# A change to a kernel

A Trainium2 kernel in Tile for eight cores. Each change is traced through the code before it is run; then its result is given, and at the end why.

## The inputs

From the reference program:

~~~python
kernel_name = 'mk_xattn_ffn_d1_seqx_r4_78718a'
~~~

The reference program's inputs, by name, type and shape, before any split over the cores:

~~~text
x: bfloat16 [4, 512, 512]
ctx_512: bfloat16 [4, 512, 128]
L0_xattn_W0: bfloat16 [8, 128, 64]
L0_xattn_a_self0: bfloat16 [8, 64]
L0_xattn_a_neigh0: bfloat16 [8, 64]
L0_xattn_b0: bfloat16 [8, 64]
L0_xattn_W1: bfloat16 [8, 512, 64]
L0_xattn_a_self1: bfloat16 [8, 64]
L0_xattn_a_neigh1: bfloat16 [8, 64]
L0_xattn_b1: bfloat16 [8, 64]
L0_ffn_gate_w: bfloat16 [64, 512]
L0_ffn_gate_up_proj: bfloat16 [64, 512, 384]
L0_ffn_down_proj: bfloat16 [64, 192, 512]
L0_ffn_shared_gate_w: bfloat16 [384, 512]
L0_ffn_shared_up_w: bfloat16 [384, 512]
L0_ffn_shared_down_w: bfloat16 [512, 384]
~~~

## The kernel

This version passes the check below.

~~~python
import ml_dtypes
import numpy as np
import concourse.bass as bass
import concourse.tile as tile
from concourse import mybir
from concourse.libnrt import PhysicalAddress, get_dma_mask_from_physical
from concourse.kernels.custom_comms.operand import DstId, remote_transfer
from concourse.kernels.custom_comms.mesh import (
    tile_mesh_reducescatter_device,
    tile_mesh_allgather_device,
)
from concourse.kernels.custom_comms.subchip_allgather import plan
BF, F32, U32 = mybir.dt.bfloat16, mybir.dt.float32, mybir.dt.uint32
ACT, ALU, AX = mybir.ActivationFunctionType, mybir.AluOpType, mybir.AxisListType
GROUPS = [list(range(8))]
P = 128
HI = 8 * 65
FT = HI + 8 * 64
XW = FT + 16
def input_shard_spec():
    all8 = ("core_a", "core_b", "hbm")
    ab = ("core_a", "core_b")
    return {
        "x": (ab, "hbm", None),
        "ctx_512": (ab, None, None),
        "L0_ffn_gate_up_proj": (all8, None, None),
        "L0_ffn_down_proj": (all8, None, None),
    }
def _consts():
    c = np.zeros((P, 8 + 1 + 128 + 1), np.float32)
    k = np.arange(P)
    e, ch = k // 16, k % 16
    c[:, 0:8] = e[:, None] == np.arange(8)[None, :]
    c[:, 8] = ch * 128 - 4096
    c[:, 9:137] = np.arange(128)[None, :]
    c[:, 137] = k
    b = np.zeros((P, 2, P), ml_dtypes.bfloat16)
    b[:, 0] = np.eye(P)
    b[:, 1] = (e[:, None] == e[None, :]) & (ch[:, None] < ch[None, :])
    s = np.zeros((16, 8, P), ml_dtypes.bfloat16)
    for h in range(8):
        s[h, h] = s[8 + h, h] = 1
    return c, b, s
def kernel(tc: tile.TileContext, ins: dict, outs: list) -> None:
    nc = tc.nc
    x, ctx = ins["x"], ins["ctx_512"]
    out = outs[0]
    W = {k[3:]: v for k, v in ins.items() if k.startswith("L0_")}
    xg = nc.dram_tensor("xg_all", [2048, 512], BF, kind="Internal")
    rt = nc.dram_tensor("rt_all", [8, 2048], F32, kind="Internal")
    partial = nc.dram_tensor("partial_sum", [2048 + P, 512], BF, kind="Internal")
    ctab, cbf, csel = (nc.inline_tensor(v, name=n) for v, n in zip(_consts(), ("ctab", "cbf", "csel")))
    with (
        tc.sbuf_pool(name="const", bufs=1) as cp,
        tc.sbuf_pool(name="work", bufs=2) as wp,
        tc.sbuf_pool(name="att", bufs=3) as ap_,
        tc.psum_pool(name="ps", bufs=1) as pp,
    ):
        half = nc.sync.partition_id() % 2
        own_off = nc.sync.snap(half * 256)
        par_off = nc.sync.snap(256 - half * 256)
        def psum(name, tag="mm", shape=(P, 512), dt=F32):
            bufs = {"mm": 1, "mg": 1}.get(tag, 2)
            return pp.tile(list(shape), dt, name=name, tag=tag, bufs=bufs)
        bc = {}
        w0 = cp.tile([P, 8, 64], BF, name="w0")
        nc.scalar.dma_start(out=w0[:], in_=W["xattn_W0"].rearrange("h f o -> f h o"))
        def load_bc(q, n):
            t = cp.tile([P, 512], BF, name="bc_" + n)
            q.dma_start(out=t[:], in_=W["xattn_" + n].rearrange("h o -> (h o)").partition_broadcast(P))
            bc[n] = t
        def load_row(q, n):
            t = cp.tile([1, 512], BF, name="row_" + n)
            q.dma_start(out=t[:], in_=W["xattn_" + n].rearrange("h o -> (h o)").unsqueeze(0))
            bc[n] = t
        cbt = cp.tile([P, 2, P], BF, name="cbt")
        idb, ltb = cbt[:, 0], cbt[:, 1]
        load_bc(nc.scalar, "a_neigh0")
        nc.gpsimd.dma_start(out=cbt[:], in_=cbf[:])
        load_bc(nc.scalar, "a_self0")
        ctxr = cp.tile([P, 2, 2, 128], BF, name="ctxr")
        nc.sync.dma_start(
            out=ctxr[:, 0], in_=ctx[0, bass.ds(own_off, 256), :].rearrange("(p j) f -> p j f", j=2))
        nc.sync.dma_start(
            out=ctxr[:, 1], in_=ctx[0, bass.ds(par_off, 256), :].rearrange("(p j) f -> p j f", j=2))
        xm = cp.tile([P, 2, 2, 256], BF, name="xm")
        xv = x[0].rearrange("(p j) f -> p j f", j=2)
        nc.sync.dma_start(out=xm[:, :, 0], in_=xv[:, :, bass.ds(own_off, 256)])
        nc.sync.dma_start(out=xm[:, :, 1], in_=xv[:, :, bass.ds(par_off, 256)])
        load_row(nc.sync, "b0")
        load_bc(nc.gpsimd, "a_neigh1")
        load_bc(nc.gpsimd, "a_self1")
        xc = cp.tile([P, 2, 512], BF, name="xc")
        nc.sync.dma_start(out=xc[:], in_=xv)
        w1 = cp.tile([P, 4, 8, 64], BF, name="w1")
        for c in range(4):
            nc.sync.dma_start(
                out=w1[:, c], in_=W["xattn_W1"][:, c * P:(c + 1) * P, :].rearrange("h p o -> p h o"))
        load_row(nc.sync, "b1")
        sel = cp.tile([16, 8, P], BF, name="sel")
        nc.sync.dma_start(out=sel[:], in_=csel[:])
        ct = cp.tile([P, 138], F32, name="ct")
        nc.sync.dma_start(out=ct[:], in_=ctab[:])
        gw = cp.tile([64, 512], BF, name="gw")
        nc.sync.dma_start(out=gw[:], in_=W["ffn_gate_w"][:, :])
        sgu = cp.tile([P, 2, 3, 512], BF, name="sgu")
        nc.sync.dma_start(out=sgu[:, 0], in_=W["ffn_shared_gate_w"].rearrange("(c p) f -> p c f", p=P))
        nc.sync.dma_start(out=sgu[:, 1], in_=W["ffn_shared_up_w"].rearrange("(c p) f -> p c f", p=P))
        sd = cp.tile([P, 4, 384], BF, name="sd")
        nc.sync.dma_start(out=sd[:], in_=W["ffn_shared_down_w"].rearrange("(c p) f -> p c f", p=P))
        zt = cp.tile([P, 512], BF, name="zt")
        nc.gpsimd.memset(zt[:], 0.0)
        nc.sync.dma_start(out=partial[:, :].rearrange("(p r) f -> p r f", p=P),
                          in_=zt[:].unsqueeze(1).to_broadcast([P, 17, 512]))
        wgu = cp.tile([P, 8, 4, 384], BF, name="wgu")
        wdn = cp.tile([96, 8, 2, 512], BF, name="wdn")
        for e in range(0, 8, 2):
            nc.sync.dma_start(
                out=wgu[:, e:e + 2],
                in_=W["ffn_gate_up_proj"][e:e + 2].rearrange("e (c p) f -> p e c f", p=P))
        for e in range(0, 8, 4):
            nc.sync.dma_start(
                out=wdn[:, e:e + 4],
                in_=W["ffn_down_proj"][e:e + 4].rearrange("e (c p) f -> p e c f", p=96))
        mhalf = cp.tile([P, 2], F32, name="mhalf")
        nc.gpsimd.memset(mhalf[:], -0.5)
        onesr = cp.tile([1, P], BF, name="onesr")
        nc.gpsimd.memset(onesr[:], 1.0)
        f0 = cp.tile([P, 4, FT], BF, name="f0", tag="f0gx")
        xo = cp.tile([P, 2, XW], BF, name="xo")
        xp = cp.tile([P, 2, XW], BF, name="xp")
        nc.gpsimd.memset(f0[:, :, 0:HI].rearrange("p c (h w) -> p c h w", h=8)[:, :, :, 64:65], 1.0)
        nc.gpsimd.memset(xo[:, :, 0:HI].rearrange("p c (h w) -> p c h w", h=8)[:, :, :, 64:65], 1.0)
        def rstd(out, var):
            ve = wp.tile([P, 1], F32, name="ve")
            nc.vector.tensor_scalar(out=ve[:], in0=var, scalar1=1e-5, scalar2=None, op0=ALU.add)
            nc.gpsimd.tensor_tensor(out=out, in0=ve[:], in1=mhalf[:, 0:1], op=ALU.pow)
        def transposes(dst, srcs, eng=None):
            pt = psum("pt", "pt", (P, 4, P), BF)
            m = srcs[0].shape[0]
            for i, s in enumerate(srcs):
                nc.tensor.transpose(pt[:, i, 0:m], s, idb[0:m, 0:m])
            src = pt[:, 0:len(srcs), 0:m]
            if len(dst.shape) == 4:
                src = src.rearrange("p (c q) m -> p c q m", c=dst.shape[1])
            (eng or nc.vector).tensor_copy(out=dst, in_=src)
        def wa_of(wa, wt, c, i, n, eng):
            tmp = wp.tile([P, 8, 64], F32, name="watmp")
            eng.tensor_tensor(out=tmp[:], in0=wt, in1=bc[n][:].rearrange("p (h o) -> p h o", h=8), op=ALU.mult)
            with nc.allow_low_precision("scores"):
                nc.vector.tensor_reduce(out=wa[:, c, i * 8:i * 8 + 8], in_=tmp[:], axis=AX.X, op=ALU.add)
        wa0 = cp.tile([P, 1, 16], BF, name="wa0")
        wa_of(wa0, w0[:], 0, 1, "a_neigh0", nc.vector)
        wa_of(wa0, w0[:], 0, 0, "a_self0", nc.vector)
        ctxT = cp.tile([P, 4, P], BF, name="ctxT")
        transposes(ctxT[:], [ctxr[:, c // 2, c % 2] for c in range(4)])
        ctxTn = ctxT[:].rearrange("f (a j) m -> f a m j", a=2)
        sn0 = cp.tile([P, 2, 8], F32, name="sn0")
        ps = psum("s0", "mm", (P, 128))
        for j in range(2):
            nc.tensor.matmul(ps[:, 8 * j:8 * j + 8], ctxT[:, j], wa0[:, 0, 0:8], start=True, stop=True)
        nc.vector.tensor_scalar(out=sn0[:].rearrange("p j h -> p (j h)"), in0=ps[:, 0:16], scalar1=-0.8,
                                scalar2=None, op0=ALU.mult)
        M = cp.tile([P, 2, 512], F32, name="M")
        M3 = cp.tile([P, 2, 3, 512], BF, name="M3")
        for j in range(2):
            xmj = xm[:, j].rearrange("p a m -> p (a m)")
            st = wp.tile([P, 6], F32, name="bnst")
            nc.vector.bn_stats(out=st[:], in_=xmj)
            mv = wp.tile([P, 2], F32, name="mv")
            nc.vector.bn_aggr(out=mv[:], in_=st[:])
            rs = wp.tile([P, 1], F32, name="rs")
            rstd(rs[:], mv[:, 1:2])
            nc.vector.tensor_scalar(out=M[:, j], in0=xmj, scalar1=mv[:, 0:1], scalar2=rs[:],
                                    op0=ALU.subtract, op1=ALU.mult)
            nc.vector.tensor_scalar(out=M[:, j], in0=M[:, j], scalar1=1.0, scalar2=1e10,
                                    op0=ALU.subtract, op1=ALU.mult)
        def split_M(j):
            t = wp.tile([P, 512], F32, name="mt")
            nc.scalar.copy(out=M3[:, j, 0], in_=M[:, j])
            nc.vector.tensor_tensor(out=t[:], in0=M[:, j], in1=M3[:, j, 0], op=ALU.subtract)
            nc.scalar.copy(out=M3[:, j, 1], in_=t[:])
            nc.vector.tensor_tensor(out=M3[:, j, 2], in0=t[:], in1=M3[:, j, 1], op=ALU.subtract)
        def split_feat(dst, mms, bias):
            ps = psum("feat")
            for i, (l, r) in enumerate(mms):
                nc.tensor.matmul(ps[:], l, r, start=(i == 0), stop=False)
            nc.tensor.matmul(ps[:], onesr[:], bias, start=False, stop=True)
            pv = ps[:].rearrange("p (h o) -> p h o", h=8)
            hi = dst[:, 0:HI].rearrange("p (h w) -> p h w", h=8)[:, :, 0:64]
            lo = dst[:, HI:FT].rearrange("p (h w) -> p h w", h=8)
            nc.scalar.copy(out=hi, in_=pv)
            nc.vector.tensor_tensor(out=lo, in0=pv, in1=hi, op=ALU.subtract)
        ON_POOL = (0, 2, 4, 6)
        G = cp.tile([P, 4, 512], F32, name="G", tag="big")
        def head_scores(g_mm, sn, j, h):
            r = ap_.tile([P, 512], F32, name="r")
            if h in ON_POOL:
                gh = G[:, ON_POOL.index(h)]
                if j == 0:
                    gb = psum("gb", "gb")
                    g_mm(gb, h, True)
                    nc.vector.tensor_copy(out=gh, in_=gb[:])
                nc.scalar.activation(out=r[:], in_=gh, func=ACT.Relu, bias=sn[:, j, h:h + 1], scale=-0.8)
                mg = ap_.tile([P, 512], F32, name="mgs", bufs=2)
                nc.gpsimd.tensor_tensor(out=mg[:], in0=M[:, j], in1=gh, op=ALU.add)
            else:
                gb = psum("gb", "gb")
                g_mm(gb, h, True)
                nc.scalar.activation(out=r[:], in_=gb[:], func=ACT.Relu, bias=sn[:, j, h:h + 1], scale=-0.8)
                mg = psum("mg", "mg")
                for k in range(3):
                    nc.tensor.matmul(mg[:], idb, M3[:, j, k], start=(k == 0), stop=False)
                g_mm(mg, h, False)
            ne = ap_.tile([P, 512], F32, name="ne", bufs=2)
            nm = ap_.tile([P, 1], F32, name="nm")
            nc.vector.tensor_tensor_reduce(out=ne[:], in0=r[:], in1=mg[:], scale=-1.0, scalar=3.0e38,
                                           op0=ALU.add, op1=ALU.min, accum_out=nm[:])
            return ne, nm
        def attention(g_mm, sn, feats, j, post):
            for hh in range(2):
                o = psum("o", "o", (P, 4, 65))
                for h4 in range(4):
                    h = hh * 4 + h4
                    ne, nm = head_scores(g_mm, sn, j, h)
                    pr = ap_.tile([P, 512], BF, name="pr")
                    nc.scalar.activation(out=pr[:], in_=ne[:], func=ACT.Exp, bias=nm[:], scale=-1.0)
                    prv = pr[:].rearrange("p (a m j) -> p a j m", a=2, j=2)
                    prT = ap_.tile([P, 4, P], BF, name="prT")
                    transposes(prT[:], [prv[:, c // 2, c % 2] for c in range(4)])
                    for c in range(4):
                        f = feats[c]
                        nc.tensor.matmul(o[:, h4, 0:65], prT[:, c], f[:, h * 65:h * 65 + 65],
                                         start=(c == 0), stop=False)
                        nc.tensor.matmul(o[:, h4, 0:64], prT[:, c], f[:, HI + h * 64:HI + h * 64 + 64],
                                         start=False, stop=(c == 3))
                ri = wp.tile([P, 4, 1], F32, name="ri")
                nc.vector.reciprocal(out=ri[:], in_=o[:, :, 64:65])
                t = wp.tile([P, 4, 64], F32, name="elt")
                nc.vector.tensor_tensor(out=t[:], in0=o[:, :, 0:64], in1=ri[:].to_broadcast([P, 4, 64]),
                                        op=ALU.mult)
                ex = wp.tile([P, 4, 64], F32, name="elx")
                nc.scalar.activation(out=ex[:], in_=t[:], func=ACT.Exp)
                nc.vector.tensor_scalar(out=ex[:], in0=ex[:], scalar1=1.0, scalar2=1.0, op0=ALU.min,
                                        op1=ALU.subtract)
                hv = wp.tile([P, 256], F32, name="hv")
                nc.vector.scalar_tensor_tensor(
                    out=hv[:], in0=t[:].rearrange("p h o -> p (h o)"), scalar=0.0,
                    in1=ex[:].rearrange("p h o -> p (h o)"), op0=ALU.max, op1=ALU.add)
                post(j, hh, hv)
        def g_mm0(ps, h, first):
            nc.tensor.matmul(ps[:].rearrange("p (a m j) -> p a m j", a=2, j=2),
                             wa0[:, 0, 8 + h:9 + h].to_broadcast([P, P]), ctxTn, start=first, stop=True)
        for c in range(4):
            split_feat(f0[:, c],
                       [(ctxT[:, c], w0[:].rearrange("p h o -> p (h o)"))], bc["b0"][:])
        split_M(0)
        wa1 = cp.tile([P, 4, 16], BF, name="wa1")
        hT = cp.tile([P, 4, 2, 2, P], BF, name="hT", tag="hlT")
        sn1 = cp.tile([P, 2, 8], F32, name="sn1")
        def split_T(dT, src, hl, j, hh):
            cols = slice(hh * 256, hh * 256 + 256)
            nc.scalar.copy(out=hl[:, 0, cols], in_=src)
            nc.vector.tensor_tensor(out=hl[:, 1, cols], in0=src, in1=hl[:, 0, cols], op=ALU.subtract)
            transposes(dT[:, 2 * hh:2 * hh + 2, :, j], [hl[:, q, (2 * hh + c) * P:(2 * hh + c + 1) * P] for c in range(2) for q in range(2)])
        hls = {}
        def post0(j, hh, hv):
            if hh == 0:
                hls[j] = wp.tile([P, 2, 512], BF, name="hl")
            split_T(hT, hv[:], hls[j], j, hh)
            if hh == 0:
                if j == 0:
                    for c in range(4):
                        wa_of(wa1, w1[:, c], c, 0, "a_self1", nc.gpsimd)
                        wa_of(wa1, w1[:, c], c, 1, "a_neigh1", nc.gpsimd)
                return
            split_feat(xo[:, j, 0:FT],
                       [(hT[:, c, q, j], w1[:, c].rearrange("p h o -> p (h o)"))
                        for c in (2, 3, 0, 1) for q in range(2)], bc["b1"][:])
            pg = psum("pg", "mm", (P, 128))
            for c in range(4):
                nc.tensor.matmul(pg[:, 0:16], hT[:, c, 0, j], wa1[:, c], start=(c == 0), stop=(c == 3))
            nc.vector.tensor_scalar(out=sn1[:, j], in0=pg[:, 0:8], scalar1=-0.8, scalar2=None, op0=ALU.mult)
            nc.vector.tensor_copy(out=xo[:, j, FT:FT + 8], in_=pg[:, 8:16])
            nc.vector.tensor_tensor(out=xo[:, j, FT + 8:FT + 16], in0=pg[:, 8:16],
                                    in1=xo[:, j, FT:FT + 8], op=ALU.subtract)
        f0s = [f0[:, c] for c in range(4)]
        attention(g_mm0, sn0, f0s, 0, post0)
        split_M(1)
        attention(g_mm0, sn0, f0s, 1, post0)
        gwT = cp.tile([P, 4, 64], BF, name="gwT")
        transposes(gwT[:], [gw[:, c * P:(c + 1) * P] for c in range(4)], nc.any)
        sguT = cp.tile([P, 2, 3, 4, P], BF, name="sguT")
        for g in range(2):
            for s in range(3):
                transposes(sguT[:, g, s], [sgu[:, g, s, c * P:(c + 1) * P] for c in range(4)], nc.any)
        sdT = cp.tile([P, 3, 4, P], BF, name="sdT")
        for s in range(3):
            transposes(sdT[:, s], [sd[:, c, s * P:(s + 1) * P] for c in range(4)], nc.any)
        with tc.collective(replica_groups=GROUPS, shared_outs=[xp[:]], sems=2) as cc:
            passed = cc.remote_sem_update_broadcast(cc.sems[1]).ins
            for arm in tc.SwitchCoreId([mybir.EngineType.Pool], n=128):
                mine = plan(2, 0)[arm.pa.phys]
                dst = [w.dst for w in mine.writes if w.dst != arm.pa.phys][0]
                pa = PhysicalAddress.from_phys(dst)
                cc.remote_dma_fused([remote_transfer(
                    dst_ids=[DstId(rid=pa.rid, pnc=pa.pnc)],
                    dma_engine_mask=get_dma_mask_from_physical(arm.pa.phys, dst),
                    remote_sem=cc.sems[0].sem, src=xo[:], dst=xp[:])])
            n_eng = bin(get_dma_mask_from_physical(0, [w.dst for w in plan(2, 0)[0].writes if w.dst != 0][0])).count("1")
            cc.wait_inc(cc.sems[0], n_eng, acquire=[xp[:]])
            cc.wait_inc(cc.sems[1], passed.remote_sem_inc(), acquire=[xp[:]])
        f1 = [xo[:, 0], xo[:, 1], xp[:, 0], xp[:, 1]]
        g1 = cp.tile([16, 2, P, 2], BF, name="g1")
        for a in range(2):
            pt = psum("pt", "pt", (P, 4, P), BF)
            for j in range(2):
                nc.tensor.transpose(pt[0:16, j], f1[2 * a + j][:, FT:FT + 16], idb)
            nc.vector.tensor_copy(out=g1[:, a].rearrange("k m j -> k j m"), in_=pt[0:16, 0:2])
        def g_mm1(ps, h, first):
            nc.tensor.matmul(ps[:], sel[:, h], g1[:].rearrange("k a m j -> k (a m j)"), start=first, stop=True)
        x2 = cp.tile([P, 2, 512], F32, name="x2")
        xnb = cp.tile([P, 2, 512], BF, name="xnb")
        xnT = cp.tile([P, 4, 2, 2, P], BF, name="xnT", tag="hlT")
        st1 = cp.tile([P, 2, 2, 6], F32, name="st1")
        vT = cp.tile([64, P, 2], F32, name="vT")
        def post1(j, hh, hv):
            cols = slice(hh * 256, hh * 256 + 256)
            nc.vector.tensor_tensor(out=x2[:, j, cols], in0=hv[:], in1=xc[:, j, cols], op=ALU.add)
            nc.vector.bn_stats(out=st1[:, j, hh], in_=x2[:, j, cols])
            if hh == 0:
                return
            mv = wp.tile([P, 2], F32, name="mv")
            nc.vector.bn_aggr(out=mv[:], in_=st1[:, j])
            rs = wp.tile([P, 1], F32, name="rs")
            rstd(rs[:], mv[:, 1:2])
            xn = wp.tile([P, 512], F32, name="xn", bufs=1)
            hl = wp.tile([P, 2, 512], BF, name="hl")
            for q in range(2):
                c2 = slice(q * 256, q * 256 + 256)
                nc.vector.tensor_scalar(out=xn[:, c2], in0=x2[:, j, c2], scalar1=mv[:, 0:1], scalar2=rs[:],
                                        op0=ALU.subtract, op1=ALU.mult)
                split_T(xnT, xn[:, c2], hl, j, q)
            nc.gpsimd.tensor_copy(out=xnb[:, j], in_=hl[:, 0])
            ps = psum("logit", "mm", (P, 128))
            for c in range(4):
                for q in range(2):
                    nc.tensor.matmul(ps[:, 0:64], xnT[:, c, q, j], gwT[:, c],
                                     start=(c == 0 and q == 0), stop=(c == 3 and q == 1))
            nmx = wp.tile([P, 1], F32, name="nmx")
            nc.vector.tensor_reduce(out=nmx[:], in_=ps[:, 0:64], axis=AX.X, op=ALU.max, negate=True)
            sm = wp.tile([P, 1], F32, name="gsm")
            ex = wp.tile([P, 64], F32, name="gex")
            nc.scalar.activation(out=ex[:], in_=ps[:, 0:64], func=ACT.Exp, bias=nmx[:], scale=1.0,
                                 accum_out=sm[:])
            nc.vector.reciprocal(out=sm[:], in_=sm[:])
            nc.vector.tensor_scalar(out=ex[:], in0=ex[:], scalar1=sm[:], scalar2=None, op0=ALU.mult)
            t8 = wp.tile([P, 8], F32, name="t8")
            nc.vector.max(out=t8[:], in_=ex[:])
            gt = wp.tile([P, 64], F32, name="ggt")
            cnt = wp.tile([P, 1], F32, name="gcnt")
            nc.vector.tensor_scalar(out=gt[:], in0=ex[:], scalar1=t8[:, 5:6], scalar2=0.0, op0=ALU.is_gt,
                                    op1=ALU.add, accum_out=cnt[:])
            eq = wp.tile([P, 64], F32, name="geq")
            nc.vector.tensor_scalar(out=eq[:], in0=ex[:], scalar1=t8[:, 5:6], scalar2=None, op0=ALU.is_equal)
            pf = wp.tile([P, 64], F32, name="gpf")
            nc.vector.tensor_tensor_scan(out=pf[:], data0=eq[:], data1=eq[:], initial=cnt[:], op0=ALU.add,
                                         op1=ALU.bypass)
            nc.vector.scalar_tensor_tensor(out=eq[:], in0=pf[:], scalar=6.5, in1=eq[:], op0=ALU.is_lt, op1=ALU.mult)
            nc.vector.tensor_tensor(out=gt[:], in0=gt[:], in1=eq[:], op=ALU.add)
            val = wp.tile([P, 64], F32, name="gval")
            vb16 = wp.tile([P, 64], BF, name="gvb")
            nc.vector.scalar_tensor_tensor(out=val[:], in0=ex[:], scalar=1.0, in1=gt[:], op0=ALU.add,
                                           op1=ALU.mult)
            nc.vector.tensor_scalar(out=vb16[:], in0=val[:], scalar1=1.0, scalar2=None, op0=ALU.subtract)
            pt = psum("pt", "pt", (P, 4, P), BF)
            nc.tensor.transpose(pt[0:64, 0], vb16[:], idb)
            nc.vector.tensor_copy(out=vT[:, :, j], in_=pt[0:64, 0])
        attention(g_mm1, sn1, f1, 0, post1)
        attention(g_mm1, sn1, f1, 1, post1)
        xg_v = xg[:, :].rearrange("(q j) f -> q (j f)", j=2)
        with tc.collective(replica_groups=GROUPS, shared_outs=[rt[:, :], xg[:, :]], sems=2) as cc:
            n0 = cc.remote_dma_broadcast_einops(
                rt[:, :], vT[:].rearrange("e p j -> e (p j)"), remote_sem=cc.sems[0],
                rearrange="R (S e) t -> S e (R t)")
            n1 = cc.remote_dma_broadcast_einops(
                xg_v, xnb[:].rearrange("p j f -> p (j f)"), remote_sem=cc.sems[1],
                repeat="R p f -> S (R p) f")
            cc.wait_inc(cc.sems[0], n0, acquire=[rt[:, :]])
            cc.wait_inc(cc.sems[1], n1, acquire=[xg[:, :]])
        hid = cp.tile([P, 3, 2, P], BF, name="shid")
        for s in range(3):
            ps = psum("mm2", "gb")
            for g in range(2):
                for c in range(4):
                    nc.tensor.matmul(ps[:, g * 256:(g + 1) * 256], sguT[:, g, s, c],
                                     xnT[:, c, 0].rearrange("p j m -> p (j m)"), start=(c == 0), stop=(c == 3))
            th = wp.tile([P, 256], F32, name="sth")
            nc.scalar.activation(out=th[:], in_=ps[:, 0:256], func=ACT.Tanh, scale=0.5)
            nc.vector.scalar_tensor_tensor(out=th[:], in0=th[:], scalar=1.0, in1=ps[:, 0:256], op0=ALU.add,
                                           op1=ALU.mult)
            nc.vector.tensor_tensor(out=hid[:, s].rearrange("p j m -> p (j m)"), in0=th[:], in1=ps[:, 256:512],
                                    op=ALU.mult)
        base = cp.tile([P, 2, 512], F32, name="base")
        for j in range(2):
            ps = psum("mm2", "gb")
            for s in range(3):
                nc.tensor.matmul(ps[:], hid[:, s, j], sdT[:, s].rearrange("p c m -> p (c m)"),
                                 start=(s == 0), stop=(s == 2))
            nc.vector.scalar_tensor_tensor(out=base[:, j], in0=ps[:], scalar=0.5, in1=x2[:, j], op0=ALU.mult,
                                           op1=ALU.add)
        va = cp.tile([P, P], F32, name="va")
        nc.sync.dma_start(out=va[:], in_=rt[:, :].rearrange("e (c t) -> (e c) t", t=P))
        mk = cp.tile([P, P], F32, name="mk")
        nc.vector.tensor_scalar(out=mk[:], in0=va[:], scalar1=0.0, scalar2=None, op0=ALU.is_ge)
        cs = cp.tile([P, P], F32, name="cs")
        nc.vector.tensor_tensor_scan(out=cs[:], data0=mk[:], data1=mk[:], initial=0.0, op0=ALU.add, op1=ALU.bypass)
        vb = cp.tile([P, P], BF, name="vb")
        nc.gpsimd.tensor_copy(out=vb[:], in_=va[:])
        tot = cp.tile([P, 1], BF, name="tot")
        nc.vector.tensor_copy(out=tot[:], in_=cs[:, 127:128])
        iota = ct[:, 9:137]
        ps = psum("mm2", "gb")
        nc.tensor.matmul(ps[:, 0:1], ltb, tot[:], start=True, stop=True)
        eb = cp.tile([P, 1], F32, name="eb")
        nc.vector.tensor_copy(out=eb[:], in_=ps[:, 0:1])
        en = cp.tile([P, 1], F32, name="en")
        nc.vector.tensor_tensor(out=en[:], in0=eb[:], in1=tot[:], op=ALU.add)
        csg = cp.tile([P, 129], BF, name="csg")
        nc.vector.tensor_scalar(out=csg[:, 0:128], in0=cs[:], scalar1=eb[:], scalar2=None, op0=ALU.add)
        nc.vector.tensor_copy(out=csg[:, 128:129], in_=ct[:, 8:9])
        oh = cp.tile([P, P], F32, name="oh")
        nc.vector.tensor_scalar(out=oh[:], in0=iota, scalar1=eb[:], scalar2=None, op0=ALU.is_ge)
        nc.vector.scalar_tensor_tensor(out=oh[:], in0=iota, scalar=en[:], in1=oh[:], op0=ALU.is_lt, op1=ALU.mult)
        ohe = cp.tile([P, 8, P], BF, name="ohe")
        for e in range(8):
            nc.vector.tensor_scalar(out=ohe[:, e], in0=oh[:], scalar1=ct[:, e:e + 1], scalar2=None,
                                    op0=ALU.mult)
        cnt = cp.tile([P, 8], F32, name="cnt")
        cof = cp.tile([P, 8], F32, name="cof")
        for e in range(8):
            ps = psum("mm2", "gb")
            nc.tensor.matmul(ps[:, 0:129], ohe[:, e], csg[:], start=True, stop=True)
            le = wp.tile([P, P], F32, name="le")
            nc.vector.tensor_scalar(out=le[:], in0=ps[:, 0:128], scalar1=ct[:, 137:138], scalar2=0.0,
                                    op0=ALU.is_le, op1=ALU.add, accum_out=cnt[:, e:e + 1])
            nc.vector.tensor_copy(out=cof[:, e:e + 1], in_=ps[:, 128:129])
        ix = cp.tile([P, 8], F32, name="ix")
        nc.vector.scalar_tensor_tensor(out=ix[:], in0=cnt[:], scalar=4096.0, in1=cof[:], op0=ALU.add, op1=ALU.add)
        ig = cp.tile([P, 8], U32, name="ig")
        nc.vector.tensor_scalar(out=ig[:], in0=ix[:], scalar1=2047.0, scalar2=None, op0=ALU.min)
        trash = cp.tile([P, 1], F32, name="trash")
        nc.vector.tensor_scalar(out=trash[:], in0=ct[:, 137:138], scalar1=2048.0, scalar2=None, op0=ALU.add)
        isc = cp.tile([P, 8], U32, name="isc")
        nc.vector.tensor_scalar(out=isc[:], in0=ix[:], scalar1=trash[:], scalar2=None, op0=ALU.min)
        wt = cp.tile([P, 8], F32, name="wt")
        for e in range(8):
            ps = psum("mm2", "gb")
            nc.tensor.matmul(ps[:, 0:128], ohe[:, e], vb[:], start=True, stop=True)
            wsel = wp.tile([P, P], F32, name="wsel")
            nc.vector.scalar_tensor_tensor(out=wsel[:], in0=iota, scalar=cnt[:, e:e + 1], in1=ps[:, 0:128],
                                           op0=ALU.is_equal, op1=ALU.mult, accum_out=wt[:, e:e + 1])
        nc.vector.tensor_scalar(out=wt[:], in0=wt[:], scalar1=0.5, scalar2=None, op0=ALU.mult)
        gx = cp.tile([P, 8, 512], BF, name="gx", tag="f0gx")
        for e in range(8):
            nc.gpsimd.indirect_dma_start(
                out=gx[:, e], out_offset=None, in_=xg[:, :],
                in_offset=bass.IndirectOffsetOnAxis(ap=ig[:, e:e + 1], axis=0))
        for e in range(8):
            gxT = wp.tile([P, 4, P], BF, name="gxT")
            transposes(gxT[:], [gx[:, e, c * P:(c + 1) * P] for c in range(4)], nc.any)
            ps = psum("gu", "gb", (96, 4, P))
            for i in range(4):
                for c in range(4):
                    nc.tensor.matmul(ps[:, i], wgu[:, e, c, i * 96:(i + 1) * 96], gxT[:, c],
                                     start=(c == 0), stop=(c == 3))
            th = wp.tile([96, 2, P], F32, name="eth")
            nc.scalar.activation(out=th[:], in_=ps[:, 0:2], func=ACT.Tanh, scale=0.5)
            nc.vector.scalar_tensor_tensor(out=th[:], in0=th[:], scalar=1.0, in1=ps[:, 0:2], op0=ALU.add,
                                           op1=ALU.mult)
            hd = wp.tile([96, 2, P], BF, name="ehd")
            nc.vector.tensor_tensor(out=hd[:], in0=th[:], in1=ps[:, 2:4], op=ALU.mult)
            po = psum("eo", "o")
            for i in range(2):
                nc.tensor.matmul(po[:], hd[:, i], wdn[:, e, i], start=(i == 0), stop=(i == 1))
            eo = wp.tile([P, 512], BF, name="eob", bufs=4)
            nc.scalar.activation(out=eo[:], in_=po[:], func=ACT.Copy, scale=wt[:, e:e + 1])
            nc.gpsimd.indirect_dma_start(
                out=partial[:, :], out_offset=bass.IndirectOffsetOnAxis(ap=isc[:, e:e + 1], axis=0),
                in_=eo[:], in_offset=None, compute_op=ALU.add)
        rsum = cp.tile([P, 1024], BF, name="rsum")
        tile_mesh_reducescatter_device(
            tc, rsum[:], partial[0:2048, :].rearrange("(q j) f -> q (j f)", j=2), "R (S p) f -> S p f",
            replica_groups=GROUPS)
        fin = cp.tile([P, 1024], BF, name="fin")
        nc.vector.tensor_tensor(out=fin[:], in0=rsum[:], in1=base[:].rearrange("p j f -> p (j f)"), op=ALU.add)
        fall = cp.tile([P, 8, 1024], BF, name="fall", tag="big")
        tile_mesh_allgather_device(tc, fall[:], fin[:], "R p f -> S p R f", replica_groups=GROUPS)
        nc.sync.dma_start(
            out=out.rearrange("b (h p j) f -> p (b h) (j f)", h=2, j=2), in_=fall[:])
~~~

## The check

Each version is built for the chip and then run in the instruction-level simulator with its race detector on. The run must end, and the outputs must be finite and agree with the reference within bounds. A version can fail by a data race, a semaphore race, a deadlock, NaN or inf, wrong values, a read of memory that it has not written, or a refusal by the build. The simulator fills memory that was never written with NaN and refuses most reads of bytes that still belong to an earlier tile. Tile gives a tile its slot at its first write; tiles of one tag take their slots in the order in which the code first writes them, while other ready work may be reordered; a deadlock over slots is found when the kernel is built. The race detector takes semaphore waits and drains, with what follows from them, as order. Queue order serves between TensorE's matmuls and transposes, except in the row-tile case below; on another engine it does not order a compute instruction's write after an earlier compute instruction's read, whatever the distance. It also counts as data races, when nothing orders them, two engines on one PSUM bank and 32-partition quadrant, reads included; two matmuls from different row tiles of one tiling mode into one bank and quadrant; and two Pool instructions in which different Q7 cores both read or both write the same 16 partitions, the cores being counted from each operand's start partition. A wait on an engine's compute instruction covers its earlier compute instructions. Most reads of SBUF or PSUM bytes last written under another tensor's name are refused, padding included.

## Change 1, to the kernel above

~~~diff
--- before.py
+++ after.py
@@ -193,90 +193,129 @@
             nc.vector.tensor_tensor(out=lo, in0=pv, in1=hi, op=ALU.subtract)
         ON_POOL = (0, 2, 4, 6)
         G = cp.tile([P, 4, 512], F32, name="G", tag="big")
-        def head_scores(g_mm, sn, j, h):
-            r = ap_.tile([P, 512], F32, name="r")
-            if h in ON_POOL:
-                gh = G[:, ON_POOL.index(h)]
-                if j == 0:
+        def attention(g_mm, sn, feats, post, extra):
+            tiles = [(j, h) for j in range(2) for h in range(8)]
+            st, fill = {}, list(extra)
+            def scores(t):
+                j, h = tiles[t]
+                r = ap_.tile([P, 512], F32, name="r")
+                if h in ON_POOL:
+                    gh = G[:, ON_POOL.index(h)]
+                    src = gh
+                    if j == 0:
+                        gb = psum("gb", "gb")
+                        g_mm(gb, h, True)
+                        src = gb[:]
+                        nc.vector.tensor_copy(out=gh, in_=src)
+                    mg = ap_.tile([P, 512], F32, name="mgs", bufs=2)
+                    nc.gpsimd.tensor_tensor(out=mg[:], in0=M[:, j], in1=gh, op=ALU.add)
+                else:
                     gb = psum("gb", "gb")
                     g_mm(gb, h, True)
-                    nc.vector.tensor_copy(out=gh, in_=gb[:])
-                nc.scalar.activation(out=r[:], in_=gh, func=ACT.Relu, bias=sn[:, j, h:h + 1], scale=-0.8)
-                mg = ap_.tile([P, 512], F32, name="mgs", bufs=2)
-                nc.gpsimd.tensor_tensor(out=mg[:], in0=M[:, j], in1=gh, op=ALU.add)
-            else:
-                gb = psum("gb", "gb")
-                g_mm(gb, h, True)
-                nc.scalar.activation(out=r[:], in_=gb[:], func=ACT.Relu, bias=sn[:, j, h:h + 1], scale=-0.8)
-                mg = psum("mg", "mg")
-                for k in range(3):
-                    nc.tensor.matmul(mg[:], idb, M3[:, j, k], start=(k == 0), stop=False)
-                g_mm(mg, h, False)
-            ne = ap_.tile([P, 512], F32, name="ne", bufs=2)
-            nm = ap_.tile([P, 1], F32, name="nm")
-            nc.vector.tensor_tensor_reduce(out=ne[:], in0=r[:], in1=mg[:], scale=-1.0, scalar=3.0e38,
-                                           op0=ALU.add, op1=ALU.min, accum_out=nm[:])
-            return ne, nm
-        def attention(g_mm, sn, feats, j, post):
-            for hh in range(2):
-                o = psum("o", "o", (P, 4, 65))
-                for h4 in range(4):
-                    h = hh * 4 + h4
-                    ne, nm = head_scores(g_mm, sn, j, h)
-                    pr = ap_.tile([P, 512], BF, name="pr")
-                    nc.scalar.activation(out=pr[:], in_=ne[:], func=ACT.Exp, bias=nm[:], scale=-1.0)
-                    prv = pr[:].rearrange("p (a m j) -> p a j m", a=2, j=2)
-                    prT = ap_.tile([P, 4, P], BF, name="prT")
-                    transposes(prT[:], [prv[:, c // 2, c % 2] for c in range(4)])
-                    for c in range(4):
-                        f = feats[c]
-                        nc.tensor.matmul(o[:, h4, 0:65], prT[:, c], f[:, h * 65:h * 65 + 65],
-                                         start=(c == 0), stop=False)
-                        nc.tensor.matmul(o[:, h4, 0:64], prT[:, c], f[:, HI + h * 64:HI + h * 64 + 64],
-                                         start=False, stop=(c == 3))
+                    src = gb[:]
+                    mg = psum("mg", "mg")
+                    for k in range(3):
+                        nc.tensor.matmul(mg[:], idb, M3[:, j, k], start=(k == 0), stop=False)
+                    g_mm(mg, h, False)
+                nc.scalar.activation(out=r[:], in_=src, func=ACT.Relu, bias=sn[:, j, h:h + 1], scale=-0.8)
+                st[t] = [r, mg]
+            def maxes(t):
+                r, mg = st[t]
+                ne = ap_.tile([P, 512], F32, name="ne", bufs=2)
+                nm = ap_.tile([P, 1], F32, name="nm")
+                nc.vector.tensor_tensor_reduce(out=ne[:], in0=r[:], in1=mg[:], scale=-1.0, scalar=3.0e38,
+                                               op0=ALU.add, op1=ALU.min, accum_out=nm[:])
+                st[t] = [ne, nm]
+            def exps(t):
+                ne, nm = st[t]
+                pr = ap_.tile([P, 512], BF, name="pr")
+                nc.scalar.activation(out=pr[:], in_=ne[:], func=ACT.Exp, bias=nm[:], scale=-1.0)
+                st[t] = pr
+            def turn(t):
+                prv = st[t][:].rearrange("p (a m j) -> p a j m", a=2, j=2)
+                prT = ap_.tile([P, 4, P], BF, name="prT")
+                transposes(prT[:], [prv[:, c // 2, c % 2] for c in range(4)])
+                st[t] = prT
+            def values(t):
+                j, h = tiles[t]
+                if h % 4 == 0:
+                    st["o"] = psum("o", "o", (P, 4, 65))
+                o, prT = st["o"], st.pop(t)
+                for c in range(4):
+                    f = feats[c]
+                    nc.tensor.matmul(o[:, h % 4, 0:65], prT[:, c], f[:, h * 65:h * 65 + 65],
+                                     start=(c == 0), stop=False)
+                    nc.tensor.matmul(o[:, h % 4, 0:64], prT[:, c], f[:, HI + h * 64:HI + h * 64 + 64],
+                                     start=False, stop=(c == 3))
+                if h % 4 == 3:
+                    fill.insert(0, finish(j, h // 4, o))
+            def finish(j, hh, o):
                 ri = wp.tile([P, 4, 1], F32, name="ri")
                 nc.vector.reciprocal(out=ri[:], in_=o[:, :, 64:65])
                 t = wp.tile([P, 4, 64], F32, name="elt")
                 nc.vector.tensor_tensor(out=t[:], in0=o[:, :, 0:64], in1=ri[:].to_broadcast([P, 4, 64]),
                                         op=ALU.mult)
+                yield
                 ex = wp.tile([P, 4, 64], F32, name="elx")
                 nc.scalar.activation(out=ex[:], in_=t[:], func=ACT.Exp)
+                yield
                 nc.vector.tensor_scalar(out=ex[:], in0=ex[:], scalar1=1.0, scalar2=1.0, op0=ALU.min,
                                         op1=ALU.subtract)
                 hv = wp.tile([P, 256], F32, name="hv")
                 nc.vector.scalar_tensor_tensor(
                     out=hv[:], in0=t[:].rearrange("p h o -> p (h o)"), scalar=0.0,
                     in1=ex[:].rearrange("p h o -> p (h o)"), op0=ALU.max, op1=ALU.add)
-                post(j, hh, hv)
+                yield from post(j, hh, hv)
+            def work(n=1):
+                while fill and n:
+                    try:
+                        next(fill[0])
+                        n -= 1
+                    except StopIteration:
+                        fill.pop(0)
+            n = len(tiles)
+            with tc.manual_schedule():
+                for step in range(n + 4):
+                    for lag, stage in ((2, exps), (4, values), (0, scores), (2, turn), (1, maxes)):
+                        if 0 <= step - lag < n:
+                            stage(step - lag)
+                    work()
+                work(-1)
         def g_mm0(ps, h, first):
             nc.tensor.matmul(ps[:].rearrange("p (a m j) -> p a m j", a=2, j=2),
                              wa0[:, 0, 8 + h:9 + h].to_broadcast([P, P]), ctxTn, start=first, stop=True)
         for c in range(4):
-            split_feat(f0[:, c],
-                       [(ctxT[:, c], w0[:].rearrange("p h o -> p (h o)"))], bc["b0"][:])
+            split_feat(f0[:, c], [(ctxT[:, c], w0[:].rearrange("p h o -> p (h o)"))], bc["b0"][:])
         split_M(0)
+        split_M(1)
         wa1 = cp.tile([P, 4, 16], BF, name="wa1")
         hT = cp.tile([P, 4, 2, 2, P], BF, name="hT", tag="hlT")
         sn1 = cp.tile([P, 2, 8], F32, name="sn1")
+        def scores_of_w1():
+            for c in range(4):
+                for i, n in enumerate(("a_self1", "a_neigh1")):
+                    tmp = wp.tile([P, 8, 64], F32, name="watmp")
+                    nc.gpsimd.tensor_tensor(out=tmp[:], in0=w1[:, c], op=ALU.mult,
+                                            in1=bc[n][:].rearrange("p (h o) -> p h o", h=8))
+                    yield
+                    with nc.allow_low_precision("scores"):
+                        nc.vector.tensor_reduce(out=wa1[:, c, i * 8:i * 8 + 8], in_=tmp[:], axis=AX.X, op=ALU.add)
         def split_T(dT, src, hl, j, hh):
             cols = slice(hh * 256, hh * 256 + 256)
             nc.scalar.copy(out=hl[:, 0, cols], in_=src)
+            yield
             nc.vector.tensor_tensor(out=hl[:, 1, cols], in0=src, in1=hl[:, 0, cols], op=ALU.subtract)
-            transposes(dT[:, 2 * hh:2 * hh + 2, :, j], [hl[:, q, (2 * hh + c) * P:(2 * hh + c + 1) * P] for c in range(2) for q in range(2)])
+            yield
+            transposes(dT[:, 2 * hh:2 * hh + 2, :, j],
+                       [hl[:, q, (2 * hh + c) * P:(2 * hh + c + 1) * P] for c in range(2) for q in range(2)])
+            yield
         hls = {}
         def post0(j, hh, hv):
             if hh == 0:
                 hls[j] = wp.tile([P, 2, 512], BF, name="hl")
-            split_T(hT, hv[:], hls[j], j, hh)
+            yield from split_T(hT, hv[:], hls[j], j, hh)
             if hh == 0:
-                if j == 0:
-                    for c in range(4):
-                        wa_of(wa1, w1[:, c], c, 0, "a_self1", nc.gpsimd)
-                        wa_of(wa1, w1[:, c], c, 1, "a_neigh1", nc.gpsimd)
                 return
-            split_feat(xo[:, j, 0:FT],
-                       [(hT[:, c, q, j], w1[:, c].rearrange("p h o -> p (h o)"))
-                        for c in (2, 3, 0, 1) for q in range(2)], bc["b1"][:])
             pg = psum("pg", "mm", (P, 128))
             for c in range(4):
                 nc.tensor.matmul(pg[:, 0:16], hT[:, c, 0, j], wa1[:, c], start=(c == 0), stop=(c == 3))
@@ -284,10 +323,12 @@
             nc.vector.tensor_copy(out=xo[:, j, FT:FT + 8], in_=pg[:, 8:16])
             nc.vector.tensor_tensor(out=xo[:, j, FT + 8:FT + 16], in0=pg[:, 8:16],
                                     in1=xo[:, j, FT:FT + 8], op=ALU.subtract)
-        f0s = [f0[:, c] for c in range(4)]
-        attention(g_mm0, sn0, f0s, 0, post0)
-        split_M(1)
-        attention(g_mm0, sn0, f0s, 1, post0)
+            yield
+            split_feat(xo[:, j, 0:FT],
+                       [(hT[:, c, q, j], w1[:, c].rearrange("p h o -> p (h o)"))
+                        for c in range(4) for q in range(2)], bc["b1"][:])
+            yield
+        attention(g_mm0, sn0, [f0[:, c] for c in range(4)], post0, [scores_of_w1()])
         gwT = cp.tile([P, 4, 64], BF, name="gwT")
         transposes(gwT[:], [gw[:, c * P:(c + 1) * P] for c in range(4)], nc.any)
         sguT = cp.tile([P, 2, 3, 4, P], BF, name="sguT")
@@ -328,31 +369,35 @@
             cols = slice(hh * 256, hh * 256 + 256)
             nc.vector.tensor_tensor(out=x2[:, j, cols], in0=hv[:], in1=xc[:, j, cols], op=ALU.add)
             nc.vector.bn_stats(out=st1[:, j, hh], in_=x2[:, j, cols])
+            yield
             if hh == 0:
                 return
             mv = wp.tile([P, 2], F32, name="mv")
             nc.vector.bn_aggr(out=mv[:], in_=st1[:, j])
             rs = wp.tile([P, 1], F32, name="rs")
             rstd(rs[:], mv[:, 1:2])
+            yield
             xn = wp.tile([P, 512], F32, name="xn", bufs=1)
             hl = wp.tile([P, 2, 512], BF, name="hl")
             for q in range(2):
                 c2 = slice(q * 256, q * 256 + 256)
                 nc.vector.tensor_scalar(out=xn[:, c2], in0=x2[:, j, c2], scalar1=mv[:, 0:1], scalar2=rs[:],
                                         op0=ALU.subtract, op1=ALU.mult)
-                split_T(xnT, xn[:, c2], hl, j, q)
+                yield from split_T(xnT, xn[:, c2], hl, j, q)
             nc.gpsimd.tensor_copy(out=xnb[:, j], in_=hl[:, 0])
             ps = psum("logit", "mm", (P, 128))
             for c in range(4):
                 for q in range(2):
                     nc.tensor.matmul(ps[:, 0:64], xnT[:, c, q, j], gwT[:, c],
                                      start=(c == 0 and q == 0), stop=(c == 3 and q == 1))
+            yield
             nmx = wp.tile([P, 1], F32, name="nmx")
             nc.vector.tensor_reduce(out=nmx[:], in_=ps[:, 0:64], axis=AX.X, op=ALU.max, negate=True)
             sm = wp.tile([P, 1], F32, name="gsm")
             ex = wp.tile([P, 64], F32, name="gex")
             nc.scalar.activation(out=ex[:], in_=ps[:, 0:64], func=ACT.Exp, bias=nmx[:], scale=1.0,
                                  accum_out=sm[:])
+            yield
             nc.vector.reciprocal(out=sm[:], in_=sm[:])
             nc.vector.tensor_scalar(out=ex[:], in0=ex[:], scalar1=sm[:], scalar2=None, op0=ALU.mult)
             t8 = wp.tile([P, 8], F32, name="t8")
@@ -373,11 +418,11 @@
             nc.vector.scalar_tensor_tensor(out=val[:], in0=ex[:], scalar=1.0, in1=gt[:], op0=ALU.add,
                                            op1=ALU.mult)
             nc.vector.tensor_scalar(out=vb16[:], in0=val[:], scalar1=1.0, scalar2=None, op0=ALU.subtract)
+            yield
             pt = psum("pt", "pt", (P, 4, P), BF)
             nc.tensor.transpose(pt[0:64, 0], vb16[:], idb)
             nc.vector.tensor_copy(out=vT[:, :, j], in_=pt[0:64, 0])
-        attention(g_mm1, sn1, f1, 0, post1)
-        attention(g_mm1, sn1, f1, 1, post1)
+        attention(g_mm1, sn1, f1, post1, [])
         xg_v = xg[:, :].rearrange("(q j) f -> q (j f)", j=2)
         with tc.collective(replica_groups=GROUPS, shared_outs=[rt[:, :], xg[:, :]], sems=2) as cc:
             n0 = cc.remote_dma_broadcast_einops(
~~~

### Trace

1. Hunks in order.
- `head_scores` and the old `attention` become one pipelined `attention` over 16 tiles. It touches tags r, mgs, ne, nm, pr, prT in `att`, PSUM tags gb, mg, pt, o, and tags ri, elt, elx, hv in `work`.
- Pool heads at j=0 feed Relu from `gb` instead of `G`.
- `finish` becomes a generator, driven by `work` from the list `fill`, all under `tc.manual_schedule()`.
- `split_M(1)` moves ahead of the first attention.
- `scores_of_w1` replaces the `wa_of` calls for `wa1` and yields between the Pool multiply and the DVE reduce.
- `split_T` and `post0` become generators; `pg` moves before `split_feat`; the order of c becomes 0..3.
- `post1` becomes a generator with yields while `xn` (bufs=1), `hl`, `mv`, `rs` and `logit` are live.

2. PSUM space. Tags mm 1, mg 1, gb 2, pt 2, o 2 give 8 banks, which equals the 8 banks per partition. No tag was added, so space closes.

3. Stage slots. At step s the order is exps(s-2), values(s-4), scores(s), turn(s-2), maxes(s-1).
- `r` lives from step t to t+1, so two are live out of 3.
- `ne` is written by maxes(t) at t+1 and read by exps(t) at the start of t+2, so 2 buffers suffice.
- `prT` is written at t+2 and read at t+4. values(s-4) precedes turn(s-2), so two are live out of 3.
- `mg` is used only by odd heads. It is written at odd t and read at t+1, and the next write is at t+2, so one bank suffices.
- `o` is taken at t=0, 4, 8, 12. Its readers are in the first unit of `finish`, run in the step that inserts it.
These close.

4. Two readers of `gb`. At j=0 a Pool head's `gb` is read by `nc.vector.tensor_copy(out=gh, in_=src)` and by the Relu on ScalarE. The Trainium skill's PSUM page says two engines reading one bank and quadrant collide. Both reads name one tile, and Tile serializes same-bank pairs of engines within a tensor. Closed. Relu reads the same fp32 values as before, so the numbers do not change.

5. How does `work` order the generators? `fill.insert(0, finish(...))` puts the newest generator in front, and `next(fill[0])` advances only that one. One unit runs per step, while `finish` generators arrive every four steps, at t=3, 7, 11, 15, which are steps 7, 11, 15, 19. Is an older generator always done by then?

6. Layer 0, first trips. `fill` begins with `scores_of_w1()`, which has eight yields. Steps 0 to 6 run seven of them. The seventh emits the multiply for c=3, i=0, and the last reduce emitted is c=2, i=1. `wa1[:, 3]` is unwritten when step 7 inserts finish(0,0).

7. Units of finish(0,0): (1) ri and t; (2) Exp; (3) hv and `nc.scalar.copy`; (4) the subtract; (5) `transposes` into `hT`. Steps 7, 8, 9, 10 run units 1 to 4. Step 11 inserts finish(0,1) in front, so unit 5 has not run. finish(0,1) takes units 1 to 4 in steps 11 to 14 and stops before its transposes. finish(1,0) takes steps 15 to 18. Step 19 inserts finish(1,1) and runs its unit 1. The list is then [f11, f10, f01, f00, w1].

8. Drain. `work(-1)` never reaches n=0, so it drains from the front. f11 runs units 2 to 5 and writes `hT[:, 2:4, :, 1]`. It then emits `nc.tensor.matmul(pg[:, 0:16], hT[:, c, 0, j], wa1[:, c], ...)` for c=0..3. For j=1, `hT[:, 0:2]` comes from unit 5 of f10, which is later in the code. `wa1[:, 3]` comes from the remainder of `scores_of_w1`, which is last. Both are read before any write of theirs has been emitted. A dependency tracker sees only the later writes as write-after-read, so it cannot repair this. If the kernel reaches simulation, those operands were never written.

9. Does layer 0 also block on slots? `hl` has two buffers and there are two tiles, hls[0] and hls[1], so no third request waits. `elt`, `elx` and `hv` have all their accessors emitted by unit 4 of each suspended generator, so two buffers are enough. `pg` and feat in "mm" are each written and evacuated inside one unit. Layer 0 does not deadlock over slots.

10. Layer 1, with `fill` empty at the start. Units of hh=0: ri/t, Exp, x2/bn_stats, then the end, which is three. f00 runs at steps 7, 8, 9 and is popped at step 10. f01 is inserted at step 11 and has: (1) ri/t; (2) Exp; (3) x2; (4) mv, rs; (5) `xn`, `hl`, first copy; (6) subtract; (7) transposes; then q=1. Steps 11 to 14 run units 1 to 4.

11. f10 is inserted at step 15 and runs steps 15, 16, 17. At step 18 `next` raises StopIteration, f10 is popped, n is not decremented, and f01 runs unit 5. That unit writes `xn[:, 0:256]` and copies it to `hl`. f01's subtract, which reads `xn`, and its whole q=1 half remain.

12. Step 19 inserts f11 in front and runs its unit 1. `work(-1)` then carries f11 through units 2 to 5. Unit 5 requests `xn = wp.tile([P, 512], F32, name="xn", bufs=1)` and writes it. The only slot belongs to f01's `xn`, whose remaining accessors, among them `nc.vector.tensor_tensor(... in0=src ...)` and the q=1 `tensor_scalar`, are emitted only after f11 is exhausted.

13. Can the order be broken? f11's first write of `xn` is on VectorE and waits for the release of f01's tile. The release waits for f01's VectorE subtract, which lies behind that write in the code. The block is `tc.manual_schedule()`, whose body is not printed; its name says the emitted order is kept. With that order kept, the write and the release wait on each other, a cycle over slots found at build. Were other ready work still moved ahead, f01's subtract could run and only the fault of step 8 would remain.

14. Remaining places. `mv` and `rs` of f01 and f11 fit two buffers. `hl` of f01 and f11 also fit two. `split_M(1)` early only needs `M[:, 1]`, which is already written. `xo` is read by the collective after the attention block.

15. Weighing. Two faults come from the same newest-first list. The slot cycle on `xn` in layer 1 is met at build, before any simulation. The reads of unwritten `hT` and `wa1` are certain too, but only show when the kernel runs. The forecast is a deadlock at build, with the unwritten read next if the scheduler may reorder inside the block.

Verdict before the run: it deadlocks (chance of passing: 2 in 100).

### Result

The version deadlocked.

~~~text
concourse.bass_interp.DeadlockException: Deadlock detected!
Tile xn_1534 (needed by I-1536, InstTensorScalarPtr from kernel.py::384) is waiting for a slot of tag 'xn' (without tag= or offset=, a tile's tag is its name) of pool 'work' (bufs=1); all of that tag's slots are held by xn_1505.
If the tiles on a line above must be live at the same time, raise bufs= for their tag or give some of them another tag.
Core 0, ins I-1537, InstTensorCopy from kernel.py::305 deadlocked waiting for instruction I-1536, InstTensorScalarPtr from kernel.py::384 to complete in instruction I-1537
Core 0, ins I-1538, InstTensorTensor from kernel.py::307 deadlocked waiting for instruction I-1537, InstTensorCopy from kernel.py::305 to complete in instruction I-1538
Core 0, ins I-1538, InstTensorTensor from kernel.py::307 deadlocked waiting for instruction I-1536, InstTensorScalarPtr from kernel.py::384 to complete in instruction I-1538
Core 0, ins I-1540, InstMatmult from kernel.py::142 deadlocked waiting for instruction I-1537, InstTensorCopy from kernel.py::305 to complete in instruction I-1540
Core 0, ins I-1541, InstMatmult from kernel.py::142 deadlocked waiting for instruction I-1538, InstTensorTensor from kernel.py::307 to complete in instruction I-1541
Core 0, ins I-1541, InstMatmult from kernel.py::142 deadlocked waiting for instruction I-1540, InstMatmult from kernel.py::142 to start in instruction I-1541
Core 0, ins I-1542, InstMatmult from kernel.py::142 deadlocked waiting for instruction I-1537, InstTensorCopy from kernel.py::305 to complete in instruction I-1542
Core 0, ins I-1542, InstMatmult from kernel.py::142 deadlocked waiting for instruction I-1541, InstMatmult from kernel.py::142 to start in instruction I-1542
Core 0, ins I-1543, InstMatmult from kernel.py::142 deadlocked wait
~~~

## Trying a fix

Steps 11 to 13 found it: `xn_1534`, needed by I-1536 at kernel.py::384, is f11's tile, and holder `xn_1505` is f01's. The message is cut at its end. A repair must run finishers oldest first, which also cures step 8's early reads.

~~~diff
--- before.py
+++ after.py
@@ -249,5 +249,5 @@
                                      start=False, stop=(c == 3))
                 if h % 4 == 3:
-                    fill.insert(0, finish(j, h // 4, o))
+                    fill.append(finish(j, h // 4, o))
             def finish(j, hh, o):
                 ri = wp.tile([P, 4, 1], F32, name="ri")
~~~

Appending finishes f01 before f11 starts, so one `xn` suffices. In layer 0, `wa1` completes at step 8; f00 and f01 write `hT` before `pg` at step 18. Waiting could now hold `o`: its third tile comes at step 12 after release at step 8, its fourth at step 16 after release at step 13. Layer 1 releases earlier. The remaining risk is a race or unmodelled wait under `tc.manual_schedule()`, hidden until now. Chance of passing: 87 in 100.

The patched version passed the check.

The run confirms that one `xn` slot suffices once `fill` is served in order; the patched version was not run on a chip. It shows no separate symptom of step 8's reads. The patch cures the fault and gives up newest-first service, so `o` can be released later. "A repair must run finishers oldest first" is too strong: `bufs=2` for `xn`, if SBUF had room for a second slot, would lift this slot wait, though not step 8's reads.

## Why change 1 failed

A tag with `bufs=1` lends its slot again only after the last use of the tile that holds it. If that last use comes later in a kept order than the next tile's first write, neither can proceed. The one-slot rule comes from the code, the slot wait from the message. Before the change, epilogues were emitted whole, one after another.

On a chip. The build stops while the instructions are being ordered, so no program exists and nothing reaches a chip.

The trace in hindsight. Steps 11 and 12 decided it, and recounting agrees with them. Step 13 rested on the unprinted body of `tc.manual_schedule()`; the result settles that the emitted order was not rearranged enough to free the slot.

The second fault of steps 6 to 8 also recounts, but the build stopped first, so no run showed it. The patched version lacks it: the last reduce of `scores_of_w1` is emitted at step 8, and the epilogues go in order, so both halves of `hT` for a given j are written before its `pg` reads them.

To carry over. When straight-line epilogues become generators served from a list, play the list by hand through the final drain: a newest-first list can suspend an older epilogue that holds the last free slot of a tag which a newer epilogue needs (here the only slot of `xn`), or one that writes data a newer epilogue reads.
